# A change to a kernel

A Trainium2 kernel in raw Bass. Each change is traced through the code before it is run; then its result is given, and at the end why.

## The inputs

From the reference program:

~~~python
kernel_name = 'mk_decoder_postln_d2_seqx_r8_f597c8'
~~~

The reference program's inputs, by name, type and shape:

~~~text
x: float32 [32, 128, 128]
ctx_1024: float32 [32, 128, 128]
L0_attn_Wq: float32 [128, 2048]
L0_attn_Wk: float32 [128, 2048]
L0_attn_Wv: float32 [128, 2048]
L0_attn_Wo: float32 [2048, 128]
L0_attn_omega: float32 [16, 32]
L0_attn_mu_raw: float32 [16]
L0_attn_sigma_raw: float32 [16]
L0_attn_eta_raw: float32 [16]
L0_attn_gamma_raw: float32 [16]
L0_attn_tau: float32 [16]
L0_attn_nu_raw: float32 [16]
L0_xattn_igate_w: float32 [8, 384]
L0_xattn_igate_b: float32 [8]
L0_xattn_fgate_w: float32 [8, 384]
L0_xattn_fgate_b: float32 [8]
L0_xattn_ln_scale: float32 [128]
L0_ffn_gate_w: float32 [128, 8]
L0_ffn_gate_b: float32 [8]
L0_ffn_sh_w1: float32 [128, 512]
L0_ffn_sh_b1: float32 [512]
L0_ffn_sh_w2: float32 [512, 128]
L0_ffn_sh_b2: float32 [128]
L0_ffn_ew1: float32 [8, 128, 512]
L0_ffn_eb1: float32 [8, 512]
L0_ffn_ew2: float32 [8, 512, 128]
L0_ffn_eb2: float32 [8, 128]
L1_attn_Wqt: float32 [128, 32]
L1_attn_Wkt: float32 [128, 32]
L1_attn_Wqs: float32 [128, 96]
L1_attn_Wks: float32 [128, 96]
L1_attn_Wv: float32 [128, 128]
L1_attn_Wout: float32 [128, 128]
L1_attn_bout: float32 [128]
L1_attn_w_sigma: float32 [1]
L1_xattn_W: float32 [128, 256]
L1_xattn_b: float32 [128]
L1_ffn_gate_w: float32 [8, 128]
L1_ffn_lb_bias: float32 [8]
L1_ffn_expert_gate_w: float32 [8, 64, 128]
L1_ffn_expert_up_w: float32 [8, 64, 128]
L1_ffn_expert_down_w: float32 [8, 128, 64]
L1_ffn_shared_gate_w: float32 [128, 128]
L1_ffn_shared_up_w: float32 [128, 128]
L1_ffn_shared_down_w: float32 [128, 128]
~~~

## The kernel

This version passes the check below. Parts that the changes do not touch are left out, as marked.

~~~python
import math
from contextlib import ExitStack
import concourse.bass as bass
from concourse import mybir
B, N, D = 32, 128, 128
GB = 4
G = B // GB
W = GB * N
H0, DH0 = 16, 64
H1, DH1 = 8, 16
E0, I0 = 8, 512
CH = I0 // 128
# ... lines 13 to 15 left out
QUADS, SLOTS = 4, H2 // 4
# ... lines 17 to 21 left out
def tally(g, ahead, per, k):
    return g * per + (ahead * per + k)
def decoder(nc, a, out, x5_scratch, x5T_scratch):
# ... lines 25 to 28 left out
    with ExitStack() as ctx:
        def sb(name, *shape, dtype=fp32):
            return ctx.enter_context(nc.sbuf_tensor(name, list(shape), dtype))
        def sem(name):
            return ctx.enter_context(nc.semaphore(name))
        bank = [ctx.enter_context(nc.psum_tensor(f"bank{i}", [128, W], fp32)) for i in range(8)]
        def rows(ap, d=D):
            return ap[:, 0:GB * d].rearrange("p (b d) -> p b d", b=GB)
        work = sb("work", 128, 24 * W)
        wk = [work[:, i * W:(i + 1) * W] for i in range(24)]
        streamed = ("x_row", "x_T", "ctx_row", "ctx_T")
        phase2 = ("w_g1", "w_u1", "w_d1", "sel2")
        res = {name: sb("sb_" + name, *a[name].shape) for name in a
# ... lines 42 to 48 left out
        ident, dist, mask_ij, mask_ji, tramp, cols = (res[k] for k in
# ... lines 50 to 74 left out
        x_row, x_T, ctx_T = sb("x_row", 128, GB, D), sb("x_T", 128, W), sb("ctx_T", 128, W)
        v1 = sb("v1", 128, GB, H1, DH1 + 1)
        act_row = [sb(f"act_row{i}", 128, GB, D) for i in range(2)]
        act_T, seq_T = sb("act_T", 128, W), sb("seq_T", 128, W)
        row_x = sb("row_x", 128, GB, D)
        resid_x, resid_a = rows(wk[21]), rows(wk[22])
        hid = [sb(f"hid{c}", 128, W)[:] for c in range(CH)]
        moe_bias, acc = sb("moe_bias", 128, GB, D), sb("acc", 128, GB, D)
        class Norm:
            def __init__(self, name, like=None):
                if like is None:
                    self.st, self.mv = sb(name + "_st", 128, GB, 6), sb(name + "_mv", 128, GB, 2)
                    self.ln, self.rstd = sb(name + "_ln", 128, GB), sb(name + "_rstd", 128, GB)
                else:
                    self.st, self.mv, self.ln, self.rstd = like.st, like.mv, like.ln, like.rstd
                self.stats, self.ready, self.out = sem(name + "_stats"), sem(name + "_ready"), sem(name + "_out")
        norm_x, norm_t = Norm("norm_x"), Norm("norm_t")
        nrm = sb("nrm", 128, 2, 8)
        norm_rows = sb("norm_rows", 128, 2, N)
        negmax = sb("negmax", 128, 2, GB)
        esum = sb("esum", 128, 4, GB)
        rsum = sb("rsum", 128, 2, GB)
        gate = [wk[6 + i][0:8, :] for i in range(6)]
        aT, eM = sb("aT", 128, GB, H1), sb("eM", 128, GB, H1)
# ... lines 99 to 109 stand in the diff
        sel = sb("sel", 128, GB, E1)
        logit1, sel1 = sb("logit1", 128, G, GB, E1), sb("sel1", 128, G + 1, GB, E1)
        router_sum = sb("router_sum", 128, 2, E1)
        wmean = sb("wmean", 8, 4)
        selT, sel2b = sb("selT", 8, W, dtype=bf16), sb("sel2b", 8, PAIRS, 128, dtype=bf16)
        wmean_row = sb("wmean_row", 128, PAIRS)
        loaded, loaded_first, tables, par_a, par_v = (sem(n) for n in (
            "loaded", "loaded_first", "tables", "par_a", "par_v"))
        in_x, in_ctx = sem("in_x"), sem("in_ctx")
        chain_v, chain_a = sem("chain_v"), sem("chain_a")
        q_proj, k_proj, v_proj = sem("q_proj"), sem("k_proj"), sem("v_proj")
        q_parts, k_parts, qk_rot = sem("q_parts"), sem("k_parts"), sem("qk_rot")
        squares, norms, norms_sb, diag_done = sem("squares"), sem("norms"), sem("norms_sb"), sem("diag_done")
        norm_sums, norm_sums_sb = sem("norm_sums"), sem("norm_sums_sb")
        v_sb, score, maha, log_done = sem("v_sb"), sem("score"), sem("maha"), sem("log_done")
        logits, exped, prob, prob_T, prob_T_sb = (sem(n) for n in
                                                  ("logits", "exped", "prob", "prob_T", "prob_T_sb"))
        fold, fold_sb, sums_inv, head_out = (sem(n) for n in ("fold", "fold_sb", "sums_inv", "head_out"))
        x_tr, x_T_sb, t_tr, t_T_sb = (sem(n) for n in ("x_tr", "x_T_sb", "t_tr", "t_T_sb"))
        attn_out, ctx_read, v2_clear = sem("attn_out"), sem("ctx_read"), sem("v2_clear")
        bias_ps, bias_in, half_down = sem("bias_ps"), sem("bias_in"), sem("half_down")
        gates, gate_v, gate_a, gate_rows, gate_T, gate_aT, gate_eM = (sem(n) for n in (
            "gates", "gate_v", "gate_a", "gate_rows", "gate_T", "gate_aT", "gate_eM"))
        gate_max, gate_tot = sem("gate_max"), sem("gate_tot")
        mx_bc, arg_done, dmat, ctx_masked, qk1, c_done, num = (sem(n) for n in (
            "mx_bc", "arg_done", "dmat", "ctx_masked", "qk1", "c_done", "num"))
        rt_logit, rt_v, rt_a, rt_w, rt_wT, rt_wT_sb, xb_done = (sem(n) for n in (
            "rt_logit", "rt_v", "rt_a", "rt_w", "rt_wT", "rt_wT_sb", "xb_done"))
        up, gelu, down, moe_acc = sem("up"), sem("gelu"), sem("down"), sem("moe_acc")
# ... lines 139 to 144 stand in the diff
        in2_all = 16 * (len(phase2) + 4)
        tot, sums_done, in2, selT_ps, selT_sb = (sem(n) for n in ("tot", "sums_done", "in2", "selT_ps", "selT_sb"))
        gup, silu, h_done, y4, out_done = (sem(n) for n in ("gup", "silu", "h_done", "y4", "out_done"))
        norm_f = Norm("norm_f", norm_t)
        block = ctx.enter_context(nc.Block())
        def expert(k):
            return k + 1 if k < E0 else 0
# ... lines 152 to 156 left out
        def _(sp):
            for name in for_tables:
                sp.dma_start(res[name][:], a[name]).then_inc(loaded_first, 16)
            for name in rest:
                sp.dma_start(res[name][:], a[name]).then_inc(loaded, 16)
# ... lines 162 to 170 left out
            with sp.Fori(0, G - 1) as g:
# ... lines 172 to 174 left out
                sp.dma_start(x5_scratch[bass.ds(g, 1)].rearrange("g p n -> (g p) n"),
                             act_row[0][:].rearrange("p b d -> p (b d)")).then_inc(stored, 16)
# ... lines 177 to 179 left out
            sp.wait_ge(attn_out, G)
# ... lines 181 to 187 left out
            sp.dma_start(x5_all[:, g], act_row[0][:].rearrange("p b d -> p (b d)")).then_inc(in2, 16)
            with sp.Fori(0, G) as g:
                sp.wait_ge(norm_f.out, g + 2)
                sp.dma_start(out[bass.ds(g, 1)].rearrange("g b t d -> t (g b) d"),
                             act_row[0][:]).then_inc(out_done, 16)
            sp.wait_ge(out_done, 16 * G + 16)
        @block.vector
        def _(dve):
            v = nc.vector
            count = [0]
            def link(ins):
                count[0] += 1
                ins.then_inc(chain_v, 1)
                dve.wait_ge(chain_v, count[0])
# ... lines 202 to 302 left out
            def attn0_slot(s, g, d):
                n = lambda k: tally(g, d, H0, k)
                h = s - 5
                if 0 <= h < H0:
# ... lines 307 to 309 left out
                    v.reciprocal(rsum[:, h % 2, :], esum[:, h % 4, :]).then_inc(sums_inv, 1)
# ... lines 311 to 378 left out
            def xattn(g, d):
# ... lines 380 to 407 left out
                link(v.reciprocal(rden[:], den[:]))
                hr = act_row[1][:].rearrange("p b (h d) -> p b h d", h=H1)
                for i in range(2):
                    last = v.tensor_tensor(hr[:, 2 * i:2 * i + 2], nv[i][:, :, :, 0:DH1],
                                           rden[:, 2 * i:2 * i + 2].unsqueeze(3).broadcast_to([128, 2, H1, DH1]),
                                           ALU.mult)
                link(last)
                norm(norm_x, g, 1, act_row[1], resid_x, ahead=d)
                dve.wait_ge(norm_x.out, tally(g, d, LNS, 2))
                link(v.tensor_tensor(resid_x, resid_x, res["ln_scale"][:].unsqueeze(1).broadcast_to([128, GB, D]),
                                     ALU.mult))
                link(v.tensor_tensor(resid_x, resid_x, row_x[:], ALU.add))
                norm(norm_x, g, 2, resid_x, act_row[1], ahead=d)
            def context_sum():
                v.tensor_reduce(csum[:], rows(ctx_T), X, ALU.add).then_inc(ctx_read, 1)
            pr, oh1, oh2, t, ex = (r[:] for r in rt)
            m1, m2, r, ssum, rs = (q[:] for q in r1)
            def router_softmax(g, d):
                dve.wait_ge(rt_logit, tally(g, d, 1, 1))
                link(v.tensor_tensor(pr, bank[7][:, 0:32].rearrange("p (b e) -> p b e", b=GB),
# ... lines 428 to 435 stand in the diff
                top2(pr, oh1, oh2, m1, m2, t, r)
                link(v.tensor_tensor(ssum, m1, m2, ALU.add))
                link(v.tensor_scalar(ssum, ssum, 1.0e-9, None, ALU.add))
                link(v.reciprocal(rs, ssum))
                link(v.tensor_tensor(oh1, oh1, bc(m1), ALU.mult))
# ... lines 441 to 450 stand in the diff
                if k == 0:
                    dve.wait_ge(bias_in, g + 1)
                else:
                    dve.wait_ge(moe_acc, g * E0S + k)
                if k < E0:
                    for b in range(GB):
                        last = v.scalar_tensor_tensor(acc[:, b], y[:, b], wexp[:, b, k:k + 1],
                                                      (moe_bias if k == 0 else acc)[:, b], ALU.mult, ALU.add)
                else:
                    last = v.tensor_tensor(acc[:], y, acc[:], ALU.add)
                last.then_inc(moe_acc, 1)
            def heads_and_experts(g, d, heads, experts):
# ... lines 463 to 472 stand in the diff
                if experts:
                    add_expert(0, g)
                    add_expert(1, g)
                if heads:
                    attn0_sum(g, d)
                if experts:
                    add_expert(2, g)
                if heads:
                    attn0_norm(g, d)
                if experts:
                    add_expert(3, g)
                if heads:
                    gates_forget(g, d)
                    gates_scan(g, d)
                if experts:
                    add_expert(4, g)
                    add_expert(5, g)
                if heads:
                    gates_columns(g, d)
                if experts:
                    for k in range(6, E0S):
                        add_expert(k, g)
            def experts_norm(g):
# ... lines 496 to 505 stand in the diff
                v.tensor_scalar(q2, bank[0][:], q_scale[:], None, ALU.mult).then_inc(q2_sb, 1)
                def split_max(i):
                    P = m2_parts[i]
                    rest_of = rden2[0:8, :]
                    dve.wait_ge(mx2_T, g * 2 + i + 1)
                    link(v.tensor_copy(P[0:8, :], bank[7][0:8, :]))
                    link(v.tensor_tensor(rest_of, bank[7][0:8, :], P[0:8, :], ALU.subtract))
                    link(v.tensor_copy(P[32:40, :], rest_of))
                    v.tensor_tensor(P[64:72, :], rest_of, P[32:40, :], ALU.subtract).then_inc(mx2_sb, 1)
                for n in range(SLOTS):
                    dve.wait_ge(s2, g * SLOTS + n + 1)
                    for r in range(QUADS):
                        v.tensor_reduce(max2[:, :, n, r], rows(ring2[(4 * n + r) % 6]), X, ALU.max).then_inc(mx2, 1)
# ... lines 519 to 535 stand in the diff
                                bank[3][:, 0:GB * E1].rearrange("p (b e) -> p b e", b=GB),
                                res["lb_bias"][:].unsqueeze(1).broadcast_to([128, GB, E1]),
                                ALU.add).then_inc(rl_v, 1)
            restart()
            heads_and_experts(0, 0, True, False)
# ... lines 541 to 557 stand in the diff
            ex, pr, oh1, oh2, t = half_tiles
            m1, m2, r, ssum, rs = (wk[5][:, i * B:(i + 1) * B] for i in range(5))
            link(v.tensor_scalar(ex, ex, 1.0, None, ALU.add))
            link(v.reciprocal(pr, ex))
# ... lines 562 to 564 left out
            link(v.reciprocal(rs, ssum))
            link(v.tensor_tensor(sel1[:, 0:G].rearrange("p g b e -> p (g b) e"), oh1, oh2, ALU.add))
# ... lines 567 to 570 left out
            v.tensor_reduce(router_sum[:, 0], sel1[:, 0:G].rearrange("p g b e -> p e (g b)"), X, ALU.add)
# ... lines 572 to 576 left out
            link(v.reciprocal(wmean[:, 2:3], wmean[:, 0:1]))
# ... lines 578 to 586 left out
            with dve.Fori(0, G) as g:
                restart()
                for p in range(BLK):
                    dve.wait_ge(silu, g * BLK + p + 1)
                    dve.wait_ge(gup, g * BLK + p + 1)
                    hid = wk[2 + p]
                    if p < PAIRS:
                        link(v.tensor_tensor(hid[:], bank[2 + p % 2][:], wk[p % 2][:], ALU.mult))
                        v.tensor_tensor(hid[:], bank[4 + p % 2][:], hid[:], ALU.mult).then_inc(h_done, 1)
                    else:
                        v.tensor_tensor(hid[:], bank[2 + p % 2][:], wk[p % 2][:], ALU.mult).then_inc(h_done, 1)
                dve.wait_ge(y4, g + 1)
                x5 = x5_all[:, bass.ds(g, 1)].rearrange("p g (b d) -> p (g b) d", b=GB)
                v.tensor_tensor(acc[:], rows(bank[7]), x5, ALU.add).then_inc(sum_read, 1)
# ... lines 601 to 604 left out
        def _(act):
            count = [0]
            def link(ins):
                count[0] += 1
                ins.then_inc(chain_a, 1)
                act.wait_ge(chain_a, count[0])
# ... lines 611 to 613 left out
            def fn(o, i, f, **k):
                return nc.scalar.activation(o, i, f, **k)
# ... lines 616 to 619 left out
            fn(p_abs[:], p_abs[:], ACT.Ln, bias=1.0).then_inc(par_a, 1)
            fn(p_sig[:], par[:, 80:97], ACT.Exp, scale=-1.0).then_inc(par_a, 1)
            act.wait_ge(par_v, 2)
            link(fn(dec_inv[:], dec[:], ACT.Exp, scale=-1.0))
            fn(dec[:], dec[:], ACT.Exp).then_inc(par_a, 1)
            act.wait_ge(par_v, 3)
            link(fn(bias_t[:], bias_t[:], ACT.Ln))
            fn(wgt[:], bias_t[:], ACT.Exp, scale=-1.0).then_inc(par_a, 1)
            act.wait_ge(par_v, 4)
            fn(sinT[:], red, ACT.Sin).then_inc(par_a, 1)
            act.wait_ge(par_v, 5)
            fn(cosT[:], turns, ACT.Sin).then_inc(par_a, 1)
            act.preload_act_table_set("natural_log_exp_and_others")
            for c in range(4):
                act.wait_ge(fold, c + 1)
                fn(vo[:, 4 * c:4 * c + 4].rearrange("p h d -> p (h d)"), bank[c][:], ACT.Copy).then_inc(fold_sb, 1)
            def norm(n, g, i, per=LNS, ahead=0):
                act.wait_ge(n.stats, tally(g, ahead, per, i + 1))
                link(fn(n.ln[:], n.mv[:, :, 1], ACT.Ln, bias=res["cols"][:, 5:6]))
                fn(n.rstd[:], n.ln[:], ACT.Exp, scale=-0.5).then_inc(n.ready, 1)
            def t_to_T(g, i, src_bank):
                act.wait_ge(t_tr, g * LNS + i + 1)
                fn(seq_T[:], src_bank[:], ACT.Copy).then_inc(t_T_sb, 1)
            def attn0_slot(s, g, d):
                n = lambda k: tally(g, d, H0, k)
                def square(h):
                    act.wait_ge(qk_rot, tally(g, d, 2 * H0, 2 * h + 2))
                    fn(wk[8][:], wk[4 + h % 2][:], ACT.Square)
                    fn(wk[9][:], wk[6 + h % 2][:], ACT.Square).then_inc(squares, 1)
# ... lines 649 to 663 left out
                if 0 <= h < H0:
# ... lines 665 to 667 left out
                    fn(wk[16 + h % 3][:], bank[2][:], ACT.Copy).then_inc(v_sb, 1)
                h = s - 6
                if 0 <= h < H0:
# ... lines 671 to 673 left out
                    fn(wk[19 + h % 2][:], bank[prob_T_bank(h)][:], ACT.Copy).then_inc(prob_T_sb, 1)
                h = s - 1
                if 0 <= h < H0:
                    act.wait_ge(norm_sums, n(h + 1))
                    fn(norm_rows[:].rearrange("p t n -> p (t n)"), bank[3][:, 0:2 * N], ACT.Copy).then_inc(norm_sums_sb, 1)
                    act.wait_ge(norms, n(h + 1))
                    fn(nrm[:, h % 2, :].rearrange("p (r t) -> p t r", t=2),
                       bank[3][:, 2 * N:4 * N].rearrange("p (t r w) -> p t r w", t=2, r=4)[:, :, :, 0],
                       ACT.Copy).then_inc(norms_sb, 1)
                h = s - 2
                if 0 <= h < H0:
                    act.wait_ge(maha, n(h + 1))
                    fn(bank[4 + h % 2][:], bank[4 + h % 2][:], ACT.Ln, bias=1.0).then_inc(log_done, 1)
            def attn0_norm(g, d):
# ... lines 688 to 690 left out
                fn(seq_T[:], bank[1][:], ACT.Copy).then_inc(x_T_sb, 1)
            def gates_forget(g, d):
                act.wait_ge(gate_v, tally(g, d, 1, 1))
                link(fn(gate[1][:], gate[0][:], ACT.Exp))
                fn(gate[1][:], gate[1][:], ACT.Ln, bias=res["cols"][0:8, 6:7]).then_inc(gate_a, 1)
            def gates_total(g, d):
                act.wait_ge(gate_T, tally(g, d, 1, 1))
                fn(eM[:].rearrange("p b h -> p (b h)"), bank[0][:, 0:GB * H1], ACT.Exp, scale=-1.0).then_inc(gate_eM, 1)
            def xattn(g, d):
                for h in range(H1):
                    act.wait_ge(arg_done, tally(g, d, H1, h + 1))
                    fn(wk[h % 2][:], wk[h % 2][:], ACT.Exp).then_inc(dmat, 1)
# ... lines 703 to 705 left out
                fn(act_T[:], bank[6][:], ACT.Copy).then_inc(x_T_sb, 1)
            def gelus(j, g, last=False):
                k = j // 2
                for c in (2 * (j % 2), 2 * (j % 2) + 1):
# ... lines 710 to 712 left out
                    fn(hid[c], bank[3 + c % 2][:], ACT.Gelu_apprx_tanh,
                       bias=res["b_up"][:, expert(k), c:c + 1]).then_inc(gelu, 1)
                if last:
                    act.preload_act_table_set("natural_log_exp_and_others")
            def heads_and_experts(g, d, heads, experts):
# ... lines 718 to 729 stand in the diff
                    if experts:
                        gelus(s - DRAIN, g, heads and s < H0 + 4)
                if experts:
                    gelus(5, g)
                    gelus(6, g, heads)
                if heads:
                    attn0_norm(g, d)
                if experts:
                    gelus(7, g)
                    gelus(8, g)
                    gelus(9, g, heads)
                if heads:
                    gates_forget(g, d)
                if experts:
                    for j in (10, 11, 12, 13):
                        gelus(j, g, heads and j == 13)
                if heads:
                    gates_total(g, d)
# ... lines 748 to 754 stand in the diff
                    fn(k2[n], bank[1][:], ACT.Copy, scale=slot_mask[:, n:n + 1]).then_inc(k2_masked, 1)
                act.wait_ge(qkv2, g * 3 + 3)
                act.wait_ge(v2_clear, g + 1)
                for b in range(GB):
                    v_spread = v2[:, b].rearrange("p (r n) w -> p r (n w)", r=QUADS)
                    for n in range(SLOTS):
                        last = fn(v_spread[:, :, 40 * n:40 * n + DH2],
# ... lines 762 to 767 stand in the diff
                        act.wait_ge(o2, g * SLOTS + n - 1)
# ... lines 769 to 774 stand in the diff
                t_to_T(g, 2, bank[2])
# ... lines 776 to 791 stand in the diff
            fn(selT[:], bank[6][0:8, :], ACT.Copy).then_inc(selT_sb, 1)
            with act.Fori(0, G) as g:
                restart()
                for p in range(BLK):
                    if p == PAIRS:
                        act.wait_ge(selT_ps, g + 2)
                        fn(selT[:], bank[6][0:8, :], ACT.Copy).then_inc(selT_sb, 1)
# ... lines 799 to 801 left out
                    fn(wk[p % 2][:], bank[p % 2][:], ACT.Silu).then_inc(silu, 1)
# ... lines 803 to 805 left out
        def _(pool):
# ... lines 807 to 810 left out
            def attn0_slot(s, g, d):
# ... lines 812 to 818 left out
                if 0 <= h < H0:
# ... lines 820 to 822 left out
                    q.tensor_tensor(rows(wk[(22, 10)[h % 2]]), ident[:].unsqueeze(1).broadcast_to([128, GB, N]),
                                    nrm[:, h % 2, 4:8].unsqueeze(2).broadcast_to([128, GB, N]),
# ... lines 825 to 829 left out
                if 0 <= h < H0:
                    pool.wait_ge(sums_inv, n(h + 1))
                    P = rows(wk[13 + h % 3])
                    q.tensor_tensor(P, P, rsum[:, h % 2, :].unsqueeze(2).broadcast_to([128, GB, N]),
                                    ALU.mult).then_inc(prob, 1)
            def xattn(g, d):
                pool.wait_ge(in_ctx, tally(g, d, 32, 32))
                pool.wait_ge(attn_out, tally(g, d, 1, 1))
                for h in range(H1):
                    if h >= 2:
                        pool.wait_ge(qk1, tally(g, d, H1, h - 1))
                    q.tensor_tensor(wk[2 + h % 2][:], ctx_T[:], head_mask1[:, h:h + 1].broadcast_to([128, W]),
                                    ALU.mult).then_inc(ctx_masked, 1)
                pool.wait_ge(norm_x.out, tally(g, d, LNS, 3))
                q.tensor_tensor(moe_bias[:], act_row[1][:],
                                res["b_sh"][:].unsqueeze(1).broadcast_to([128, GB, D]), ALU.add).then_inc(xb_done, 1)
                pool.wait_ge(xb_done, tally(g, d, 2, 1))
# ... lines 847 to 857 stand in the diff
            load_x(0)
            for s in range(H0 + 5):
                attn0_slot(s, 0, 0)
# ... lines 861 to 863 left out
            with pool.Fori(0, G - 1) as g:
# ... lines 865 to 869 left out
                attn1_and_tail(g)
            attn1_and_tail(G - 1)
            pool.wait_ge(sums_done, 1)
            with pool.Fori(0, G + 1) as g:
# ... lines 874 to 876 left out
        def _(pe):
            def mm(o, l, r, start=True, stop=True):
                return nc.tensor.matmul(o, l, r, start=start, stop=stop, skip_group_check=True)
            def transposes(dst, src, sem_out):
                for b in range(GB):
                    last = nc.tensor.transpose(rows(dst)[:, b], src[:, b], ident[:])
# ... lines 883 to 890 left out
            def queries_of(h, g, d):
                if h > 0:
                    pe.wait_ge(q_parts, tally(g, d, H0, h))
                mm(bank[0][:], res["wq0"][:, h], x_T[:]).then_inc(q_proj, 1)
            def keys_of(h, g, d):
                if h > 0:
                    pe.wait_ge(k_parts, tally(g, d, H0, h))
                mm(bank[1][:], res["wk0"][:, h], x_T[:]).then_inc(k_proj, 1)
# ... lines 899 to 939 left out
            def add_head(h, g, d):
# ... lines 941 to 943 left out
                for b in range(GB):
                    last = mm(rows(bank[7])[:, b], rows(wk[19 + h % 2])[:, b], rows(wk[16 + h % 3])[:, b],
                              start=h == 0 and b == 0, stop=h == H0 - 1)
                last.then_inc(head_out, 1)
            def experts_up(j, g, d, heads):
                k, e = j // 2, expert(j // 2)
                for c in (2 * (j % 2), 2 * (j % 2) + 1):
                    if j > 0:
                        pe.wait_ge(gelu, g * E0S * CH + 2 * (j - 1) + c % 2 + 1)
                    elif heads and c == 0:
                        pe.wait_ge(norms_sb, tally(g, d, H0, H0))
                    elif heads:
                        pe.wait_ge(logits, tally(g, d, H0, H0 - 1))
                    mm(bank[3 + c % 2][:], res["w_up"][:, e, c * 128:c * 128 + 128], act_T[:]).then_inc(up, 1)
            def experts_down(j, g, d, heads):
# ... lines 959 to 961 left out
                if j == 0 and heads:
                    pe.wait_ge(prob_T_sb, tally(g, d, H0, H0 - 5))
                for c in (2 * (j % 2), 2 * (j % 2) + 1):
                    pe.wait_ge(gelu, g * E0S * CH + k * CH + c + 1)
                    for b in range(GB):
# ... lines 967 to 981 stand in the diff
                    if experts and j < HALVES:
                        experts_up(j, g, d, heads)
# ... lines 984 to 994 stand in the diff
                        keys_of(s, g, d)
                    if heads and s == H0 + 6:
                        gates_of_context(g, d)
                    if heads and 0 <= s - 2 < H0:
                        norms_of(s - 2, g, d)
                    if heads and 0 <= s - 5 < H0:
                        values_of(s - 5, g, d)
                    if heads and 0 <= s - 7 < H0 - 1:
                        add_head(s - 7, g, d)
                    if heads and 0 <= s - 2 < H0:
                        scores_of(s - 2, g, d)
                    if heads and 0 <= s - 6 < H0:
                        transpose_probs(s - 6, g, d)
                    if heads and 0 <= s - 1 < H0:
                        norm_sums_of(s - 1, g, d)
                    if heads and s - 7 == H0 - 1:
# ... lines 1011 to 1015 left out
                if heads:
                    attn0_T(g, d)
                half_expert(8)
                if heads:
# ... lines 1020 to 1038 left out
            def gates_of_tokens(g, d):
                pe.wait_ge(x_T_sb, tally(g, d, 2, 1))
                mm(bank[0][0:40, :], gw[:, 0], seq_T[:], start=False).then_inc(gates, 1)
# ... lines 1042 to 1051 left out
            def xattn(g, d):
# ... lines 1053 to 1055 left out
                for s in range(H1 + 2):
                    if s < H1:
# ... lines 1058 to 1061 left out
                        mm(bank[4 + s % 2][:], sel24[:, s], m_parts[:]).then_inc(mx_bc, 1)
# ... lines 1063 to 1067 left out
                        for b in range(GB):
                            last = mm(rows(bank[6 + s % 2])[:, b], rows(wk[2 + s % 2])[:, b], rows(seq_T)[:, b],
# ... lines 1070 to 1072 left out
                    if h >= 0:
                        pe.wait_ge(c_done, n1(h + 1))
                        for b in range(GB):
                            last = mm(nv[b // 2][:, b % 2, h, :], rows(wk[4 + h % 2])[:, b], v1[:, b, h, :],
                                      start=h == 0 and b % 2 == 0)
                        last.then_inc(num, 1)
                pe.wait_ge(norm_x.out, tally(g, d, LNS, 3))
                transposes(bank[6], act_row[1], x_tr)
                pe.wait_ge(x_T_sb, tally(g, d, 2, 2))
# ... lines 1082 to 1088 stand in the diff
                mm(bank[1][:], res["wk2"][:], seq_T[:]).then_inc(qkv2, 1)
                mm(bank[0][:], res["wq2"][:], seq_T[:]).then_inc(qkv2, 1)
                for b in range(GB):
                    last = mm(rows(bank[2])[:, b], rows(seq_T)[:, b], res["wv2"][:], start=b == 0)
                last.then_inc(qkv2, 1)
                def scores2(n):
                    pe.wait_ge(k2_masked, g * SLOTS + n + 1)
                    if n == 0:
                        pe.wait_ge(q2_sb, g + 1)
                    if n == 1:
                        pe.wait_ge(k2_masked, g * SLOTS + SLOTS)
# ... lines 1100 to 1102 left out
                    for b in range(GB):
                        for r in range(QUADS):
                            rr = slice(32 * r, 32 * r + 32)
                            last = mm(rows(ring2[(4 * n + r) % 6])[:, b], rows(q2[rr])[:, b], rows(k2[n][rr])[:, b],
                                      start=b == 0)
                    last.then_inc(s2, 1)
                def turn_max(i):
                    pe.wait_ge(mx2, g * H2 + 8 * i + 8)
                    if i == 0:
                        pe.wait_ge(rt_v, logits_read)
                    if i == 1:
                        pe.wait_ge(mx2_sb, g * 2 + 1)
                    for b in range(GB):
                        last = nc.tensor.transpose(rows(bank[7][0:8])[:, b],
                                                   max2[:, b, 2 * i:2 * i + 2].rearrange("p n r -> p (n r)"), ident[:])
                    last.then_inc(mx2_T, 1)
                def scores2_T(n):
# ... lines 1120 to 1123 left out
                    for r in range(QUADS):
                        mm(ring2[(16 + 4 * n + r) % 6][:], sel24[:, (n % 2) * 4 + r], m2_parts[n // 2][:], stop=False)
                    for b in range(GB):
                        for r in range(QUADS):
                            rr = slice(32 * r, 32 * r + 32)
                            last = mm(rows(ring2[(16 + 4 * n + r) % 6])[:, b], rows(k2[n][rr])[:, b], rows(q2[rr])[:, b],
                                      start=False)
                    last.then_inc(sT2, 1)
                def heads2(n):
                    pe.wait_ge(p2, g * H2 + 4 * n + 4)
# ... lines 1134 to 1141 stand in the diff
                                      rows(prob2[(4 * n + r) % 8])[:, b], start=n == 0 and b == 0, stop=n == SLOTS - 1)
                    last.then_inc(o2, 1)
                scores2(0)
                scores2(1)
# ... lines 1146 to 1151 left out
                heads2(0)
                scores2_T(2)
                heads2(1)
# ... lines 1155 to 1167 stand in the diff
                for b in range(GB):
                    last = mm(rows(bank[1])[:, b], rows(seq_T)[:, b], res["w1x"][:], start=False)
                last.then_inc(y3, 1)
                pe.wait_ge(norm_t.out, g * LNS + 3)
                transposes(bank[2], act_row[0], t_tr)
                pe.wait_ge(t_T_sb, g * LNS + 3)
                for b in range(GB):
                    last = mm(bank[3][:, b * E1:b * E1 + E1], rows(seq_T)[:, b], res["gw1"][:], start=b == 0)
                last.then_inc(rl_logit, 1)
# ... lines 1177 to 1189 stand in the diff
            pe.wait_ge(in2, in2_all)
            pe.wait_ge(norm_f.out, 1)
            for p in range(PAIRS):
                last = mm(bank[0][:, p:p + 1], late["sel2"][:, p], wmean[:, 3:4], start=p == 0)
            last.then_inc(mean_rows, 1)
            def transpose_choices(k):
                pe.wait_ge(sel_here, k)
                for b in range(GB):
                    last = nc.tensor.transpose(bank[6][0:8, b * N:b * N + N], sel[:, b], ident[:])
                last.then_inc(selT_ps, 1)
            transpose_choices(1)
            with pe.Fori(0, G) as g:
                x5T = x5T_all[:, bass.ds(g, 1)].rearrange("p g n -> p (g n)")
                for s in range(BLK + 1):
                    p = s
                    if p < BLK:
# ... lines 1206 to 1209 left out
                        mm(bank[p % 2][:], late["w_g1"][:, p], x5T).then_inc(gate_proj, 1)
                        last = mm(bank[2 + p % 2][:], late["w_u1"][:, p], x5T)
                        if p < PAIRS:
                            pe.wait_ge(selT_sb, g + 1)
                            last = mm(bank[4 + p % 2][:], sel2b[:, p], selT[:])
# ... lines 1215 to 1224 left out
def layouts(inp):
# ... lines 1226 to 1236 left out
    def heads(w, parts):
# ... lines 1238 to 1253 left out
    a = dict(
        x_row=pad(row_groups(f["x"])), x_T=pad(T_groups(f["x"])),
        ctx_row=row_groups(f["ctx_1024"]), ctx_T=T_groups(f["ctx_1024"]),
        ident=np.eye(128, dtype=f32),
# ... lines 1258 to 1281 left out
        ones2=c(np.broadcast_to(np.arange(32) // DH2 == np.arange(SLOTS)[:, None], (128, SLOTS, 32)).astype(f32)),
# ... lines 1283 to 1308 left out
~~~

## The check

Each version is built for the chip and then run in the instruction-level simulator with its race detector on. The run must end, and the outputs must be finite and agree with the reference within bounds. A version can fail by a data race, a semaphore race, a deadlock, NaN or inf, wrong values, a read of memory that it has not written, or a refusal by the build. The simulator fills memory that was never written with NaN and refuses most reads of bytes that still belong to an earlier tile.

## Change 1, to the kernel above

~~~diff
--- before.py
+++ after.py
@@ -99,11 +99,12 @@
         den, rden = sb("den", 128, GB, H1), sb("rden", 128, GB, H1)
         rt = [sb(f"rt{i}", 128, GB, E0) for i in range(5)]
         r1 = [sb(f"r1{i}", 128, GB) for i in range(5)]
-        wexp, wexpT = sb("wexp", 128, GB, E0), wk[20][0:8, :]
+        wexp, wexpT = sb("wexp", 128, GB, E0), hid[0][0:8, :]
         v2 = work[:, 18 * W:22 * W].rearrange("p (b h w) -> p b h w", b=GB, h=H2)
         max2 = sb("max2", 128, GB, SLOTS, QUADS)
         m2_parts = [m_parts, sb("m2_parts", 72, W, dtype=bf16)]
-        q2, k2, ctx2, rden2 = wk[0], [wk[1], wk[2], wk[3], wk[16]], wk[10], wk[17]
+        q2, k2, ctx2, rden2 = wk[0], [wk[1], wk[2], wk[3], wk[16]], hid[1], wk[17]
+        with_bout, with_xb = hid[2], hid[3]
         prob2 = [wk[i] for i in (4, 5, 6, 7, 8, 9, 14, 15)]
         ring2 = [bank[i] for i in (3, 4, 5, 0, 1, 2)]
         csum, cbc = sb("csum", 128, GB), rows(wk[11])
@@ -139,6 +140,7 @@
         qkv2, q2_sb, v2_sb, k2_masked, s2, mx2, mx2_T, mx2_sb, sT2, p2, o2 = (sem(n) for n in (
             "qkv2", "q2_sb", "v2_sb", "k2_masked", "s2", "mx2", "mx2_T", "mx2_sb", "sT2", "p2", "o2"))
         o2_T, y2, y3, ctx_mean = (sem(n) for n in ("o2_T", "y2", "y3", "ctx_mean"))
+        sums2, sums2_inv = sem("sums2"), sem("sums2_inv")
         rl_logit, rl_v, rl_a, stored = (sem(n) for n in ("rl_logit", "rl_v", "rl_a", "stored"))
         sel_here, mean_rows, sum_read = sem("sel_here"), sem("mean_rows"), sem("sum_read")
         in_bias, gate_proj = sem("in_bias"), sem("gate_proj")
@@ -428,8 +430,8 @@
                                      res["gate_b0"][:].unsqueeze(1).broadcast_to([128, GB, E0]), ALU.add))
                 link(v.tensor_reduce(m1, pr, X, ALU.max))
                 v.tensor_tensor(t, pr, bc(m1), ALU.subtract).then_inc(rt_v, 1)
-            def router_choice(g):
-                dve.wait_ge(rt_a, g + 1)
+            def router_choice(g, d):
+                dve.wait_ge(rt_a, tally(g, d, 1, 1))
                 link(v.tensor_reduce(ssum, ex, X, ALU.add))
                 link(v.reciprocal(rs, ssum))
                 link(v.tensor_tensor(pr, ex, bc(rs), ALU.mult))
@@ -441,10 +443,10 @@
                 link(v.tensor_tensor(oh2, oh2, bc(m2), ALU.mult))
                 link(v.tensor_tensor(oh1, oh1, oh2, ALU.add))
                 v.tensor_tensor(wexp[:], oh1, bc(rs), ALU.mult).then_inc(rt_w, 1)
-            def router_bias(g):
-                dve.wait_ge(bias_ps, g + 1)
-                dve.wait_ge(xb_done, g * 2 + 2)
-                v.tensor_tensor(moe_bias[:], rows(bank[6]), moe_bias[:], ALU.add).then_inc(bias_in, 1)
+            def router_bias(g, d):
+                dve.wait_ge(bias_ps, tally(g, d, 1, 1))
+                dve.wait_ge(xb_done, tally(g, d, 2, 2))
+                v.tensor_tensor(moe_bias[:], rows(bank[5]), moe_bias[:], ALU.add).then_inc(bias_in, 1)
             def add_expert(k, g):
                 dve.wait_ge(half_down, g * HALVES + 2 * k + 2)
                 y = rows(bank[6])
@@ -463,10 +465,6 @@
                 for s in range(DRAIN):
                     if heads:
                         attn0_slot(s, g, d)
-                    if experts and s == 1:
-                        router_choice(g)
-                    if experts and s == 4:
-                        router_bias(g)
                 for s in range(DRAIN, H0 + 5):
                     if heads:
                         attn0_slot(s, g, d)
@@ -496,10 +494,10 @@
                 dve.wait_ge(moe_acc, g * E0S + E0S)
                 dve.wait_ge(stored, g * 32 + 16)
                 norm(norm_t, g, 0, acc, act_row[0])
-            def attn1_and_tail(g, xb_count):
+            def attn1(g, more):
                 v.tensor_scalar(cbc[:], csum[:].unsqueeze(2).broadcast_to([128, GB, N]), 1.0 / N, None,
                                 ALU.mult).then_inc(ctx_mean, 1)
-                if g is not G - 1:
+                if more:
                     dve.wait_ge(ctx_mean, g + 1)
                     context_sum()
                 dve.wait_ge(qkv2, g * 3 + 2)
@@ -519,17 +517,23 @@
                     if n == 2:
                         split_max(0)
                 split_max(1)
+                if more:
+                    router_choice(g, 1)
                 dve.wait_ge(o2, g * SLOTS + SLOTS)
-                link(v.reciprocal(rden2, bank[7][:]))
+                dve.wait_ge(sums2_inv, g + 1)
                 v.tensor_tensor(ctx2, bank[6][:], rden2, ALU.mult).then_inc(o2_T, 1)
+            def tail(g, more):
                 dve.wait_ge(y2, g + 1)
                 dve.wait_ge(in_bias, g * 2 + 1)
-                link(v.tensor_tensor(acc[:], rows(bank[3]), rows(wk[12]), ALU.add))
-                dve.wait_ge(xb_done, xb_count)
+                link(v.tensor_tensor(acc[:], rows(bank[3]), rows(with_bout), ALU.add))
+                if more:
+                    dve.wait_ge(xb_done, g * 2 + 4)
                 norm(norm_t, g, 1, acc, act_row[1])
+                if more:
+                    router_bias(g, 1)
                 dve.wait_ge(y3, g + 1)
                 dve.wait_ge(in_bias, g * 2 + 2)
-                link(v.tensor_tensor(acc[:], rows(bank[1]), rows(wk[13]), ALU.add))
+                link(v.tensor_tensor(acc[:], rows(bank[1]), rows(with_xb), ALU.add))
                 norm(norm_t, g, 2, acc, act_row[0])
                 dve.wait_ge(rl_logit, g + 1)
                 v.tensor_tensor(logit1[:, bass.ds(g, 1)].rearrange("p g b e -> p (g b) e"),
@@ -541,17 +545,21 @@
             xattn(0, 0)
             context_sum()
             router_softmax(0, 0)
+            router_choice(0, 0)
+            router_bias(0, 0)
             with dve.Fori(0, G - 1) as g:
                 restart()
                 heads_and_experts(g, 1, True, True)
                 xattn(g, 1)
                 experts_norm(g)
                 router_softmax(g, 1)
-                attn1_and_tail(g, g * 2 + 4)
+                attn1(g, True)
+                tail(g, True)
             restart()
             heads_and_experts(G - 1, 1, False, True)
             experts_norm(G - 1)
-            attn1_and_tail(G - 1, 2 * G)
+            attn1(G - 1, False)
+            tail(G - 1, False)
             restart()
             dve.wait_ge(rl_a, 1)
             half_tiles = [work[:, i * B * E1:(i + 1) * B * E1].rearrange("p (b e) -> p b e", b=B) for i in range(5)]
@@ -718,12 +726,6 @@
                 for s in range(DRAIN):
                     if heads:
                         attn0_slot(s, g, d)
-                    if experts and s == 0:
-                        act.wait_ge(rt_v, g + 1)
-                        fn(rt[4][:], rt[3][:], ACT.Exp).then_inc(rt_a, 1)
-                    if experts and s == 2:
-                        act.wait_ge(rt_wT, g + 1)
-                        fn(wexpT, bank[6][0:8, :], ACT.Copy).then_inc(rt_wT_sb, 1)
                 for s in range(DRAIN, H0 + 6):
                     if heads:
                         attn0_slot(s, g, d)
@@ -748,7 +750,13 @@
                 if experts:
                     for j in range(14, HALVES):
                         gelus(j, g, j == HALVES - 1)
-            def attn1_and_tail(g):
+            def router_exp(g, d):
+                act.wait_ge(rt_v, tally(g, d, 1, 1))
+                fn(rt[4][:], rt[3][:], ACT.Exp).then_inc(rt_a, 1)
+            def choices(g, d):
+                act.wait_ge(rt_wT, tally(g, d, 1, 1))
+                fn(wexpT, bank[4][0:8, :], ACT.Copy).then_inc(rt_wT_sb, 1)
+            def attn1(g, more):
                 t_to_T(g, 0, bank[3])
                 act.wait_ge(qkv2, g * 3 + 1)
                 for n in range(SLOTS):
@@ -762,6 +770,8 @@
                                   bank[2][:, b * D:b * D + D].rearrange("p (r n w) -> p r n w", r=QUADS, n=SLOTS)[:, :, n],
                                   ACT.Copy)
                 last.then_inc(v2_sb, 1)
+                if more:
+                    router_exp(g, 1)
                 for n in range(SLOTS):
                     act.wait_ge(sT2, g * SLOTS + n + 1)
                     if n >= 2:
@@ -769,6 +779,11 @@
                     for r in range(QUADS):
                         k = 4 * n + r
                         fn(prob2[k % 8], ring2[(16 + k) % 6][:], ACT.Exp).then_inc(p2, 1)
+                act.wait_ge(sums2, g + 1)
+                link(fn(rden2, bank[7][:], ACT.Ln))
+                fn(rden2, rden2, ACT.Exp, scale=-1.0).then_inc(sums2_inv, 1)
+                if more:
+                    choices(g, 1)
                 norm(norm_t, g, 1)
                 t_to_T(g, 1, bank[0])
                 norm(norm_t, g, 2)
@@ -776,16 +791,18 @@
             restart()
             heads_and_experts(0, 0, True, False)
             xattn(0, 0)
+            router_exp(0, 0)
+            choices(0, 0)
             with act.Fori(0, G - 1) as g:
                 restart()
                 heads_and_experts(g, 1, True, True)
                 xattn(g, 1)
                 norm(norm_t, g, 0)
-                attn1_and_tail(g)
+                attn1(g, True)
             restart()
             heads_and_experts(G - 1, 1, False, True)
             norm(norm_t, G - 1, 0)
-            attn1_and_tail(G - 1)
+            attn1(G - 1, False)
             act.wait_ge(rl_v, G)
             fn(work[:, 0:B * E1], logit1[:].rearrange("p g b e -> p (g b e)"), ACT.Exp, scale=-1.0).then_inc(rl_a, 1)
             act.wait_ge(selT_ps, 1)
@@ -847,11 +864,11 @@
                 q.tensor_tensor(moe_bias[:], moe_bias[:], act_row[1][:], ALU.add).then_inc(xb_done, 1)
             def attn1_and_tail(g):
                 pool.wait_ge(norm_t.out, g * LNS + 1)
-                q.tensor_tensor(rows(wk[12]), act_row[0][:], res["bout"][:].unsqueeze(1).broadcast_to([128, GB, D]),
+                q.tensor_tensor(rows(with_bout), act_row[0][:], res["bout"][:].unsqueeze(1).broadcast_to([128, GB, D]),
                                 ALU.add).then_inc(in_bias, 1)
                 q.memset(work[:, 18 * W:22 * W], 0.0).then_inc(v2_clear, 1)
                 pool.wait_ge(norm_t.out, g * LNS + 2)
-                q.tensor_tensor(rows(wk[13]), act_row[1][:], res["xb"][:].unsqueeze(1).broadcast_to([128, GB, D]),
+                q.tensor_tensor(rows(with_xb), act_row[1][:], res["xb"][:].unsqueeze(1).broadcast_to([128, GB, D]),
                                 ALU.add).then_inc(in_bias, 1)
             pool.wait_ge(loaded_first, 16 * len(for_tables))
             pool.wait_ge(loaded, 16 * len(rest))
@@ -967,15 +984,15 @@
                         last = mm(rows(bank[6])[:, b], rows(hid[c])[:, b], res["w_down"][:, e, c],
                                   start=b == 0 and c == 0, stop=c == CH - 1)
                 last.then_inc(half_down, 1)
-            def choices_T(g):
-                pe.wait_ge(rt_w, g + 1)
-                for b in range(GB):
-                    last = nc.tensor.transpose(bank[6][0:8, b * N:b * N + N], wexp[:, b], ident[:])
+            def choices_T(g, d):
+                pe.wait_ge(rt_w, tally(g, d, 1, 1))
+                for b in range(GB):
+                    last = nc.tensor.transpose(bank[4][0:8, b * N:b * N + N], wexp[:, b], ident[:])
                 last.then_inc(rt_wT, 1)
-            def choice_bias(g):
-                pe.wait_ge(rt_wT_sb, g + 1)
-                for b in range(GB):
-                    last = mm(rows(bank[6])[:, b], wexpT[:, b * N:b * N + N], res["b_down"][:], start=b == 0)
+            def choice_bias(g, d):
+                pe.wait_ge(rt_wT_sb, tally(g, d, 1, 1))
+                for b in range(GB):
+                    last = mm(rows(bank[5])[:, b], wexpT[:, b * N:b * N + N], res["b_down"][:], start=b == 0)
                 last.then_inc(bias_ps, 1)
             def heads_and_experts(g, d, heads, experts):
                 def half_expert(j):
@@ -984,11 +1001,7 @@
                     if experts and j > 0:
                         experts_down(j - 1, g, d, heads)
                 for s in range(H0 + 7):
-                    if experts and s == 2:
-                        choices_T(g)
-                    if experts and s == 4:
-                        choice_bias(g)
-                    if experts and s == 6:
+                    if experts and s == 3:
                         pe.wait_ge(bias_in, g + 1)
                     if heads and s < H0:
                         queries_of(s, g, d)
@@ -1082,7 +1095,7 @@
                 for b in range(GB):
                     last = mm(bank[7][:, b * E0:b * E0 + E0], rows(act_T)[:, b], res["gw0"][:], start=b == 0)
                 last.then_inc(rt_logit, 1)
-            def attn1_and_tail(g, logits_read):
+            def attn1_and_tail(g, logits_read, more):
                 pe.wait_ge(norm_t.out, g * LNS + 1)
                 transposes(bank[3], act_row[0], t_tr)
                 pe.wait_ge(t_T_sb, g * LNS + 1)
@@ -1134,8 +1147,10 @@
                     if n == 0:
                         pe.wait_ge(mx2_sb, g * 2 + 2)
                     for r in range(QUADS):
-                        mm(bank[7][32 * r:32 * r + 32, :], res["ones2"][:, n], prob2[(4 * n + r) % 8], start=n == 0,
-                           stop=n == SLOTS - 1)
+                        last = mm(bank[7][32 * r:32 * r + 32, :], res["ones2"][:, n], prob2[(4 * n + r) % 8],
+                                  start=n == 0, stop=n == SLOTS - 1)
+                    if n == SLOTS - 1:
+                        last.then_inc(sums2, 1)
                     for b in range(GB):
                         for r in range(QUADS):
                             last = mm(rows(bank[6][32 * r:32 * r + 32])[:, b], v2[:, b, 4 * r + n],
@@ -1155,13 +1170,17 @@
                 scores2_T(3)
                 heads2(2)
                 heads2(3)
+                if more:
+                    choices_T(g, 1)
                 pe.wait_ge(o2_T, g + 1)
                 for b in range(GB):
-                    last = mm(rows(bank[3])[:, b], rows(wk[10])[:, b], res["wout2"][:], start=b == 0)
+                    last = mm(rows(bank[3])[:, b], rows(ctx2)[:, b], res["wout2"][:], start=b == 0)
                 last.then_inc(y2, 1)
                 pe.wait_ge(ctx_mean, g + 1)
                 for b in range(GB):
                     mm(rows(bank[1])[:, b], cbc[:, b], res["w2x"][:], start=b == 0, stop=False)
+                if more:
+                    choice_bias(g, 1)
                 pe.wait_ge(norm_t.out, g * LNS + 2)
                 transposes(bank[0], act_row[1], t_tr)
                 pe.wait_ge(t_T_sb, g * LNS + 2)
@@ -1177,13 +1196,15 @@
             pe.wait_ge(in_x, 32)
             heads_and_experts(0, 0, True, False)
             xattn(0, 0)
+            choices_T(0, 0)
+            choice_bias(0, 0)
             with pe.Fori(0, G - 1) as g:
                 pe.wait_ge(in_x, g * 32 + 64)
                 heads_and_experts(g, 1, True, True)
                 xattn(g, 1)
-                attn1_and_tail(g, g + 2)
+                attn1_and_tail(g, g + 2, True)
             heads_and_experts(G - 1, 1, False, True)
-            attn1_and_tail(G - 1, G)
+            attn1_and_tail(G - 1, G, False)
             pe.wait_ge(sums_done, 1)
             mm(bank[0][0:8, 0:1], router_sum[:, 0], ones_col)
             mm(bank[0][0:8, 1:2], router_sum[:, 1], ones_col, start=False).then_inc(tot, 1)
~~~

### Trace

1. Diff, hunk by hunk.
   - Buffers: `wexpT` goes from wk[20] to hid[0][0:8], `ctx2` from wk[10] to hid[1], and the two bias sums from wk[12], wk[13] to hid[2], hid[3].
   - Semaphores: `sums2` and `sums2_inv` are added.
   - Vector: `router_choice` and `router_bias` take d. They leave `heads_and_experts` for `attn1`/`tail` and the prologue. `router_bias` reads bank[5] instead of bank[6], and rden2 is no longer computed here.
   - Scalar: `router_exp` and `choices` move likewise, and rden2 = exp(-ln(bank[7])).
   - Pool: only the new names.
   - Tensor: `choices_T` writes bank[4] and `choice_bias` bank[5], both moved into attn1 and the prologue. The `bias_in` wait moves from s==6 to s==3, and `sums2` is raised at n==3.

2. Counts. `tally(g, d, 1, 1)` is 1 for (0,0) and g+2 for (g,1). `rt_v` is raised once by `router_softmax(0,0)` and once per trip, so 1, 2, ..., 8. `rt_a`, `rt_w`, `rt_wT`, `rt_wT_sb`, `bias_ps` and `bias_in` follow the same pattern and end at G = 8. `xb_done` at (g,1) is g*2+4: 4 on the first trip, 16 at g=6. The last tail omits that wait, but `router_bias(6,1)` has already waited for 16. The counts agree.

3. Is there a cycle in the moved router? In trip g Scalar runs `router_exp` before its sT2 loop, and it needs only `rt_v`, raised before `attn1`. Vector runs `router_choice` after `split_max(1)`, which has already raised `mx2_sb`. Tensor meets `choices_T` after `heads2(3)`, then waits `o2_T`. Vector's `o2_T` needs `sums2_inv`, which Scalar raises before it waits for `rt_wT`. `choice_bias` needs `rt_wT_sb`, and `router_bias` needs `bias_ps` before Vector waits `y3`. Every wait points backwards, so there is no deadlock.

4. New reciprocal. `last.then_inc(sums2, 1)` sits on the last of four bank[7] matmuls at n=3; the Trainium skill states that matmuls complete in program order. Each quadrant's 32 rows are filled over the four slots, since `ones2` marks `arange(32) // DH2 == n`, so Ln sees positive sums. The table set with both Ln and Exp is preloaded by the last gelus. `link` separates the two ACTIVATEs. `rest_of`, also rden2, was finished before `mx2_sb` reached g*2+2, which precedes the heads. Bank[7] is next written by Tensor after `o2_T`, which follows `sums2_inv`. Closed.

5. hid reuse. The last expert's reads of hid end before `half_down`, hence before `moe_acc` and norm_t.out, which gates Pool's hid[2]. Vector's write of ctx2 follows that same `moe_acc` wait. Scalar's wexpT write follows `norm_t` stats. In the next trip gelu writes hid[0..3]: Vector's reads of hid[2] and hid[3] precede the stats that Scalar's `norm(norm_t, g, 1)` and `norm(norm_t, g, 2)` wait for, and Tensor's reads of hid[0] and hid[1] precede `t_tr`. The line `hid = wk[2 + p]` makes `hid` local to the Vector function, but the new code there uses only `ctx2`, `with_bout` and `with_xb`. These names are safe.

6. Banks 4 and 5 in attn1. `ring2[(16+k)%6]` for k=15 is ring2[1], bank[4]; bank[5] is last used at k=10. `heads2(3)` waits `p2` for g*H2+16, so Scalar's reads have ended before `choices_T`. Next trip, `scores_of(0)` at s=2 goes to bank[4], whose reader finished before `rt_wT_sb`. `scores_of(1)` at s=3 goes to bank[5], and `bias_in` is waited at s==3. In the prologue, banks 4 and 5 of xattn were read before `rt_w`. This holds.

7. The removed position of `router_bias` also carried an ordering. Before, Vector ran `router_bias(g)` inside `heads_and_experts(g)`, after the whole preceding tail, so Tensor's `pe.wait_ge(bias_in, g + 1)` also proved that this tail had ended. Now `router_bias(g, 1)` runs in the middle of the tail, before `y3`. What does the rest of the tail still read? Vector waits `rl_logit` and reads `bank[3][:, 0:GB * E1]`, then raises `rl_v`. Tensor's printed code never waits on `rl_v`.

8. Who writes bank[3] next in a looped trip, such as g=1 after tail(0)? With heads, `norm_sums_of(0)` uses bank[3] at s=1. Its input depends on Scalar's squares, which wait `qk_rot`, raised by Pool behind `q_parts` and `k_parts` of Vector's new-head work, which comes after the tail read. The wait line of `norm_sums_of` is left out, but that data path puts the bank[3] write behind the read. `experts_up(0)` with heads also waits `norms_sb`. Nothing fails here.

9. The last trip is `heads_and_experts(G - 1, 1, False, True)`, after tail(6).
   - Tensor's previous instructions are four matmuls into bank[3] for the router logits, the last raising `rl_logit` to 7.
   - At s=3 it waits `bias_in` for 8, a value `router_bias(6, 1)` raised before y3(6), so it passes at once.
   - No heads instruction runs.
   - `experts_up(0, 7, 1, False)` has j=0 and heads False, so all three branches (`if j > 0`, `elif heads and c == 0`, `elif heads`) are skipped. It then issues `mm(bank[3 + c % 2][:], ...)`; at c=0 this is a whole-bank write of bank[3].

10. Meanwhile Vector begins reading bank[3] only when `rl_logit` reaches 7. Tensor has no wait between raising that value and the overwrite. Could `in_x` help? It is waited only inside the Fori and before the prologue. Could act_T order it? It was ready before attn1, in xattn(6,1). Lines 1011 to 1015 are left out; no printed line supplies an `rl_v` wait. The old order was closed by `bias_in` reaching 8 only after Vector's tail(6); the new one is open.

11. Consequence: Tensor writes bank[3] while Vector reads the seventh group's router logits from the same bank and quadrants. The Trainium skill says that a TensorE write with a VectorE read on one bank × quadrant is a collision, with no arbitration. Bank[4] at c=1 has no such reader. The next up matmuls of the last trip, those of `experts_up(1)`, are ordered by `gelu` behind Scalar's reads, not behind Vector's logit read.

12. Forecast: one fault, certain in structure on the printed lines: an unordered PSUM write against a read of bank[3], when the last group's experts start after the loop. Counts, deadlock, hid reuse and the new Ln/Exp path close. A race report is expected before any value comparison.

Verdict before the run: it fails with a data race (chance of passing: 8 in 100).

### Result

The version failed with a data race.

~~~text
PsumBankConflict: PSUM bank conflict (core 0): DVE READ(bank3) and the earlier PE WRITE(bank3) both use PSUM bank 3, partitions 0-31, and nothing orders them: the earlier instruction is PE instruction #7155 and engine DVE is only synchronized with PE instructions through #7154.
Prior Instruction I-6342 :  PE Matmult wait:S[bias_in]>=8 out=[dt.float32@bank3_set:[[512, 128], [1, 512]]] in=[dt.float32@act_T_set:[[512, 128], [1, 512]], dt.float32@sb_w_up_set+512:[[4608, 128], [1, 128]]] start_tensor_calc=True stop_tensor_calc=True tile_size=(128, 128) tile_position=(0, 0)  update:S[up]++1
Current Instruction I-1912 : DVE TensorTensor out=[dt.float32@logit1_set:R[DVE_tmp_1915][[256, 128], [1, 32]]] in=[dt.float32@bank3_set:[[512, 128], [1, 32]], dt.float32@sb_lb_bias_set:[[8, 128], [0, 4], [1, 8]]] op=AluOpType.add  update:S[rl_v]++1
~~~

## Trying a fix

Steps 9 and 10 found it: PE #7155, the bank3 matmul after `bias_in`>=8, meets DVE's read into `logit1`, ordered only through #7154. Tensor needs `rl_v` at G - 1 = 7 there; `experts_up` is right, since heads trips already wait `norms_sb`.

~~~diff
--- before.py
+++ after.py
@@ -972,4 +972,6 @@
                     elif heads:
                         pe.wait_ge(logits, tally(g, d, H0, H0 - 1))
+                    elif c == 0:
+                        pe.wait_ge(rl_v, g)
                     mm(bank[3 + c % 2][:], res["w_up"][:, e, c * 128:c * 128 + 128], act_T[:]).then_inc(up, 1)
             def experts_down(j, g, d, heads):
~~~

The new branch runs once, at g = G - 1, and waits for 7, the value that tail(6) raises with its bank[3] read. Tensor has already issued everything that tail needs, so no cycle forms. The eighth raise follows the seventh on Vector, so the wait is not racy. The remaining risk is a second fault in the last trip or a wrong value from the Ln/Exp reciprocal, both of which look closed on the printed lines. Chance of passing: 88 in 100.

The patched version passed the check.

The pass confirms that the added `rl_v` wait orders the last group's first bank 3 write behind the logit add; the patched version was not run on a chip. It cures the fault, because the reading instruction itself raises `rl_v`. The one overlap given up is between that matmul, with what Tensor issues after it, and the end of tail(6). The moved router and the Ln/Exp reciprocal stay.

## Why change 1 failed

A wait covers only what its increment follows. Before the change, `router_bias` for g = 7 ran inside Vector's `heads_and_experts`, after group 6's tail in Vector order, so `bias_in` = 8 implied that the logit add was over. The same count now comes from the middle of `tail(6)`.

A run on the chip could go wrong too: the Trainium skill's PSUM page says that a TensorE write and a VectorE read on one bank and quadrant at the same time are not arbitrated, raise an error and mostly give the reader wrong data.

The trace in hindsight. Steps 7, 9 and 10 decided it, and the message bears them out. Step 10's "Tensor has no wait between raising that value and the overwrite" is too broad: the `bias_in` wait of step 9 stands there, but it is already met and orders nothing behind the add.

Step 8 leaned on a left-out line for what `norm_sums_of` waits for. The patched version adds a wait only on the branch without heads, so the looped trips needed no further wait under the checker. The pass also shows no fault, in the simulator, in what steps 2 to 6 examined: counts, deadlock, the Ln/Exp reciprocal, `hid` reuse and banks 4 and 5.

To carry over. When the increment behind an existing wait is moved earlier in its engine's program, list the later accesses on that engine that the wait used to cover, and check that each is still ordered before the next conflicting access to the same memory or PSUM bank, above all in a peeled last trip where the branches that hold other waits are skipped.
